# A change to a kernel

A Trainium2 kernel in raw Bass. Each change is traced through the code before it is run; then its result is given, and at the end why.

## The inputs

The reference program's inputs, by name, type and shape:

~~~text
L0_attn_x: float32 [4, 1024, 256]
L0_attn_Wq: float32 [256, 256]
L0_attn_bq: float32 [256]
L0_attn_Wk: float32 [256, 256]
L0_attn_bk: float32 [256]
L0_attn_Wv: float32 [256, 256]
L0_attn_bv: float32 [256]
L0_attn_W1: float32 [256, 256]
L0_attn_b1: float32 [256]
L0_attn_W2: float32 [1024, 256]
L0_attn_b2: float32 [1024]
L0_attn_W3: float32 [256, 1024]
L0_attn_b3: float32 [256]
L0_ffn_Wq: float32 [256, 256]
L0_ffn_Wk: float32 [256, 256]
L0_ffn_Wv: float32 [256, 256]
L0_ffn_Wo: float32 [256, 256]
L0_ffn_g1: float32 [256]
L0_ffn_b1: float32 [256]
L0_ffn_g2: float32 [256]
L0_ffn_b2: float32 [256]
L0_ffn_Wg: float32 [256, 8]
L0_ffn_W1: float32 [8, 256, 128]
L0_ffn_W2: float32 [8, 128, 256]
~~~

## The kernel

This version passes the check below. Parts that the changes do not touch are left out, as marked.

~~~python
from contextlib import ExitStack
import concourse.bass as bass
from concourse import mybir
ACT = mybir.ActivationFunctionType
ALU = mybir.AluOpType
AX = mybir.AxisListType
F32 = mybir.dt.float32
F32R = mybir.dt.float32r
BF16 = mybir.dt.bfloat16
U32 = mybir.dt.uint32
P = 128
B, S, D = 4, 1024, 256
HID = 1024
NH, DK = 16, 16
NE, EH = 8, 128
T = S // P
K = D // P
HALF = 512
C = S // HALF
TH = T // C
M2 = HID // P
LN_EPS = 1e-5
NORM_FLOOR = 1e-24
PARTS = 3
NPOS = 6
STACK = NPOS * DK
SHIFT_ROWS = 2
QUARTER = S // 4
HPI = 4
# ... lines 30 to 34 left out
        self.sem, self.per, self.credit = nc.alloc_semaphore(name), per, credit
    def at(self, b, n, more=0):
        n += self.credit
        assert n > 0
        return b * self.per + more + n
# ... lines 40 to 93 left out
        half = slice(TH * c, TH * c + TH)
# ... lines 95 to 101 left out
def three_products(pe, out, w, m, first, last):
    pe.matmul(out, w[0], m[0], start=first, stop=False)
    pe.matmul(out, w[0], m[1], start=False, stop=False)
    return pe.matmul(out, w[1], m[0], start=False, stop=last)
def cosine_block(nc, outer, ident, mhalf, x, x1, weights, b_qk, b_v, b_1, b_2, b_3):
    wqk, wv, w1, w2, w3 = weights
    with ExitStack() as ctx:
        def sb(name, shape, dt=F32):
            return ctx.enter_context(nc.sbuf_tensor(name, shape, dt))
        def signal(name, per, credit=0):
            return Signal(ctx, nc, name, per, credit)
# ... lines 113 to 116 left out
        qk = sb("qk", [P, T, 2 * D])
        x_res = qk[:, 0:T // 2, :].rearrange("p t (u d) -> p (t u) d", u=2)
        xn = qk[:, T // 2:T, :].rearrange("p t (u d) -> p (t u) d", u=2)
        xT = pair("xT", [P, K, S])
        qT = pair("qT", [P, K, S])
        kT = pair("kT", [P, K, S])
        v = pair("v", [P, T, D + 2])
        wide = pair("wide", [P, M2, HALF])
        oT = pair("oT", [P, K, HALF])
        h1T = pair("h1T", [P, K, HALF])
        f32 = sb("f32", [P, 2, HALF])
        v32 = f32[:, :, :].rearrange("p n (u d) -> p n u d", u=2)
        bqk_row = sb("bqk_row", [P, 2 * D])
        bv_row = sb("bv_row", [P, 2, D])
# ... lines 131 to 134 left out
        ssq = sb("ssq", [P, T, 2])
        ssq_floor = sb("ssq_floor", [P, T, 2])
        rnorm = sb("rnorm", [P, T, 2])
        rden = sb("rden", [P, T])
        banks = ctx.enter_context(nc.psum_tensor("banks", [P, 8, HALF], F32))
        X, Y = 0, 4
# ... lines 141 to 152 left out
        qk_biased = signal("qk_biased", T)
        squared = signal("squared", 2 * T, 2)
        floored = signal("floored", C)
        rnorm_ready = signal("rnorm_ready", C)
        q_scaled = signal("q_scaled", T)
# ... lines 158 to 164 stand in the diff
        NF = 2 * (T + K + M2)
# ... lines 166 to 179 left out
        CUT_P = [0, T]
        CUT_H1 = [2 * T, 2 * T + K + M2]
        CUT_H2 = [2 * T + K, 2 * T + 2 * K + M2]
# ... lines 183 to 203 left out
            def batch(b, last):
                if not last:
                    sp.wait_ge(x_normed.sem, x_normed.at(b, T))
                    load_x(b + 1)
                sp.wait_ge(qkT_ready.sem, qkT_ready.at(b, 4 * K))
                sp.dma_start(x_res, xb[b]).then_inc(xres_loaded.sem, 16)
                for c in range(C):
                    sp.wait_ge(x1_done.sem, x1_done.at(b, TH * c + TH))
                    sp.dma_start(x1b[b, :, TH * c:TH * c + TH, :], tok[:, TH * c:TH * c + TH, :])\
                        .then_inc(x1_stored[c].sem, 16)
# ... lines 214 to 220 left out
        def _(pool):
            for part, value in zip(v, (1.0, 0.0)):
                pool.memset(part[:, :, D:D + 2].bitcast(F32), value).then_inc(ones_set, 1)
            def batch(b, last):
                for c in range(C):
                    pool.wait_ge(floored.sem, floored.at(b, c + 1))
                    half = slice(TH * c, TH * c + TH)
# ... lines 228 to 233 stand in the diff
                for c in range(C):
                    ln_out.half_rstd(pool, b, c)
# ... lines 236 to 241 left out
        def _(act):
# ... lines 243 to 257 left out
            def hidden_1(b, c):
                for m in range(K):
                    n = CUT_H1[c] + m
                    make(b, n, ACT.Relu, bias=b1_col[:, m:m + 1])
                    cut_hi(b, n, h1T[0][:, m, :])
            def hidden_2(b, c):
                for m in range(M2):
# ... lines 265 to 272 stand in the diff
            with act.Fori(0, B) as b:
                for n in range(2 * K):
                    c, k = divmod(n, K)
                    act.wait_ge(xT_ready.sem, xT_ready.at(b, n + 1))
                    act.activation(xT[0][:, k, HALF * c:HALF * c + HALF], banks[:, X + n, :], ACT.Copy)\
                        .then_inc(xT_hi.sem, 1)
                for t in range(T):
                    act.wait_ge(qk_biased.sem, qk_biased.at(b, t + 1))
                    for u in range(2):
# ... lines 282 to 301 stand in the diff
                o_transposed_hi(b, 1)
# ... lines 303 to 305 left out
        def _(dve):
# ... lines 307 to 314 left out
            def attention_rows(b, c):
                for t in range(TH * c, TH * c + TH):
                    bank = banks[:, (Y, X)[c] + t % 4, :]
                    dve.wait_ge(o_ready.sem, o_ready.at(b, t + 1))
                    dve.reciprocal(rden[:, t:t + 1], bank[:, D:D + 1]).then_inc(den_inverted.sem, 1)
                    dve.wait_ge(den_inverted.sem, den_inverted.at(b, t + 1))
                    dve.tensor_scalar(tok[:, t, :], bank[:, 0:D], rden[:, t:t + 1], None, ALU.mult)\
                        .then_inc(o_done.sem, 1)
            def o_transposed_lo(b, c):
                for k in range(K):
# ... lines 325 to 332 stand in the diff
                    dve.wait_ge(h3_ready.sem, h3_ready.at(b, t + 1))
                    dve.tensor_tensor(tok[:, t, :], banks[:, (X, Y)[c] + t % 4, 0:D], b3_row[:, :], ALU.add)\
# ... lines 335 to 357 left out
            def x_transposed_lo(b):
                for n in range(2 * K):
                    c, k = divmod(n, K)
                    half = slice(HALF * c, HALF * c + HALF)
                    dve.wait_ge(xT_hi.sem, xT_hi.at(b, n + 1))
                    dve.tensor_tensor(xT[1][:, k, half], banks[:, X + n, :], xT[0][:, k, half].bitcast(F32),
                                      ALU.subtract).then_inc(xT_lo.sem, 1)
            def batch(b, last):
                for t in range(T):
                    if t == 0:
                        dve.wait_ge(x1_done.sem, x1_done.at(b, 0))
# ... lines 369 to 418 stand in the diff
                if not last:
                    x_transposed_lo(b + 1)
                block_output(b, 1)
            input_rows(0)
            x_transposed_lo(0)
            with dve.Fori(0, B - 1) as b:
                batch(b, False)
            batch(B - 1, True)
# ... lines 427 to 434 stand in the diff
                        pe.wait_ge(f32_done.sem, f32_done.at(b, n - 3))
                    if n == 0:
                        pe.wait_ge(v_biased.sem, v_biased.at(b, T // 2))
                    if kt == 0:
                        pe.wait_ge(qkT_lo.sem, qkT_lo.at(b, C * K + K * (c + 1)))
                    for k in range(K):
                        mm = three_products(pe, bank, [w[:, k, P * kt:P * kt + P] for w in kT],
                                            [m[:, k, HALF * c:HALF * c + HALF] for m in qT], k == 0, k == K - 1)
                    mm.then_inc(tile_ready.sem, 1)
            def attend(b, c):
# ... lines 445 to 451 stand in the diff
                        if t % TH == 0:
                            pe.wait_ge(lo_done.sem, lo_done.at(b, CUT_P[c] + kt + 1))
                        q = t % TH
                        mm = three_products(pe, bank, [w[:, kt, P * q:P * q + P] for w in wide],
# ... lines 456 to 505 left out
            with pe.Fori(0, B) as b:
# ... lines 507 to 515 left out
                for t in range(T):
# ... lines 517 to 520 left out
                    if t >= 4:
                        pe.wait_ge(qk_biased.sem, qk_biased.at(b, t - 3))
                    for k in range(K):
# ... lines 524 to 552 stand in the diff
                hidden_2(b, 0)
# ... lines 554 to 559 left out
def expert_block(nc, ident, mhalf, x1, out, weights, wg_in, cols):
    wqk, wv, wo, w1, w2 = weights
    with ExitStack() as ctx:
        def sb(name, shape, dt=F32):
            return ctx.enter_context(nc.sbuf_tensor(name, shape, dt))
        def signal(name, per, credit=0):
            return Signal(ctx, nc, name, per, credit)
# ... lines 567 to 570 left out
        xn = sb("xn", [P, T, D])
        cut = pair("cut", [P, NE * HALF])
        xT = [m[:, 0:K * S].rearrange("p (k s) -> p k s", k=K) for m in cut]
        oT = [m[:, K * S:2 * K * S].rearrange("p (k s) -> p k s", k=K) for m in cut]
        hidden = [m[:, :].rearrange("p (e s) -> p e s", e=NE) for m in cut]
# ... lines 576 to 581 left out
        parts = probs[:, 0:2 * K * PARTS, :].bitcast(BF16).rearrange("p (n a) s -> p n a s", a=PARTS)
# ... lines 583 to 587 left out
        early_inv = sb("early_inv", [EARLY * T, P])
# ... lines 589 to 594 stand in the diff
        neg = sb("neg", [T, 2, P])
        neg_hi = sb("neg_hi", [T, 2, P], BF16)
        neg_lo = sb("neg_lo", [T, 2, P], BF16)
        wg = sb("wg", [P, K, NE])
# ... lines 599 to 611 left out
        cwT = sb("cwT", [TH * NE, C, P])
        banks = ctx.enter_context(nc.psum_tensor("banks_b", [P, 8, HALF], F32))
        X, Y = 0, 4
        ST, PV = 4, 6
        q_dram = nc.dram_tensor("q_parts", [B, D, NPOS, S], BF16).ap()
        k_dram = nc.dram_tensor("k_parts", [B, D, NPOS, S], BF16).ap()
# ... lines 618 to 623 left out
        STEPS, STEP_GAP = 19, 6
# ... lines 625 to 627 left out
        taken = {eng: nc.alloc_semaphore(f"wait_taken_{eng}") for eng in ("sp", "pool", "dve", "pe")}
# ... lines 629 to 637 left out
        part1_done = signal("part1_done", NQ)
# ... lines 639 to 645 stand in the diff
        vh_ready = signal("vh_ready", NH)
# ... lines 647 to 667 left out
        x2_done = signal("x2_done", T)
        m_normed = signal("m_normed", T)
        xfT_ready = signal("xfT_ready", 2 * K)
        xf_done = signal("xf_done", 2 * K)
        xf_hi = signal("xf_hi", 2 * K)
        xf_lo = signal("xf_lo", 2 * K)
        gT_ready = signal("gT_ready", C)
        gT_copied = signal("gT_copied", C)
# ... lines 676 to 678 left out
        cwT_ready = signal("cwT_ready", C)
        cwT_copied = signal("cwT_copied", C)
        cw_row_loaded = signal("cw_row_loaded", 16 * C)
        cw_spread = signal("cw_spread", C)
        up_ready = signal("up_ready", C * NE)
        up_done = signal("up_done", C * NE, C * NE)
        up_hi = signal("up_hi", C * NE)
        up_lo = signal("up_lo", C * NE)
        down_ready = signal("down_ready", T)
        y_done = signal("y_done", T, T)
# ... lines 689 to 700 left out
        def _(sp):
# ... lines 702 to 704 left out
            def load_x1(b):
# ... lines 706 to 719 stand in the diff
                    sp.dma_start(stack[0:STACK, slot, :], rows[b, bass.ds(row, DK), :, :]
                                 .rearrange("r a s -> (r a) s")).then_inc(stack_loaded[slot].sem, 16)
            def heads(b, i, last):
# ... lines 723 to 725 left out
                        sp.sem_inc(taken["sp"], 1)
                        load_stack(b, j, i * HPI * DK + (HPI + j) * DK)
                    sp.wait_ge(o_copied.sem, o_copied.at(b, j + 1, i * HPI))
                    sp.sem_inc(taken["sp"], 1)
# ... lines 730 to 733 left out
                        sp.sem_inc(taken["sp"], 1)
# ... lines 735 to 738 left out
                        sp.sem_inc(taken["sp"], 1)
# ... lines 740 to 747 left out
                sp.sem_inc(taken["sp"], 1)
                sp.dma_start(early_den[:, :], o_dram[b, 0:EARLY, DK, :].rearrange("h (c s) -> h c s", c=T))\
                    .then_inc(early_loaded.sem, 16)
            def load_o(b, k):
# ... lines 752 to 755 left out
                sp.sem_inc(taken["sp"], 1)
                some = slice(NH // K * k, NH // K * (k + 1))
                sp.dma_start(o_num[:, k, :], o_dram[b, some, 0:DK, :]).then_inc(o_loaded.sem, 16)
                sp.dma_start(o_inv[:, k, :], inv_dram[b, some, :].rearrange("h (o s) -> h o s", o=1)
# ... lines 760 to 775 stand in the diff
                    load_x1(b + 1)
# ... lines 777 to 847 left out
            def batch(b, last):
                negate_max(b, 0, 0, T + 1)
                pool.wait_ge(v_copied.sem, v_copied.at(b, T // 2))
                head_values(b, 0, 0)
                with pool.Fori(0, NH // HPI - 1) as i:
                    heads(b, i, False)
                heads(b, NH // HPI - 1, True)
                if not last:
                    for c in range(C):
                        ln_z.half_rstd(pool, b + 1, c)
                for c in range(C):
                    normalise_o(b, 0, c)
                if not last:
                    for c in range(C):
                        ln_a.half_rstd(pool, b + 1, c)
                for c in range(C):
                    ln_m.half_rstd(pool, b, c)
                for c in range(C):
                    pool.wait_ge(cw_row_loaded.sem, cw_row_loaded.at(b, 16 * (c + 1)))
                    if c > 0:
                        pool.wait_ge(up_done.sem, up_done.at(b, NE * c))
                    pool.sem_inc(taken["pool"], 1)
                    pool.partition_broadcast(cw_all, cw_row[0:1, :], channels=P).then_inc(cw_spread.sem, 1)
                for c in range(C):
                    ln_o.half_rstd(pool, b, c)
# ... lines 873 to 879 left out
        def _(act):
# ... lines 881 to 894 left out
            def attention_hi(b, k):
                for c in range(C):
                    half = slice(HALF * c, HALF * c + HALF)
                    act.wait_ge(o_normed[k].sem, o_normed[k].at(b, c + 1))
                    act.activation(oT[0][:, k, half], o_num[:, k, half], ACT.Copy).then_inc(oT_hi.sem, 1)
            def heads(b, i, last):
                for j in range(HPI):
                    for n in range(NST):
                        exponential(b, i, j, n)
                        if n == C * LAG and j > 0:
                            copy_o(b, i, j - 1, last)
# ... lines 906 to 911 stand in the diff
                    act.wait_ge(xT_ready.sem, xT_ready.at(b, n + 1))
                    act.wait_ge(f_lo.sem, f_lo.at(b, n - 1))
                    act.activation(f32[:, n % 2, :], banks[:, X + n, :], ACT.Identity, bias=col["b1"][:, k:k + 1],
                                   scale=col["g1"][:, k:k + 1]).then_inc(f_done.sem, 1)
# ... lines 916 to 918 left out
                for n in range(NQ):
                    scale = DK ** -0.5 if n // C % 2 == 0 else 1.0
                    act.wait_ge(qk_ready.sem, qk_ready.at(b, n + 1))
                    half = slice(HALF * (n % C), HALF * (n % C) + HALF)
# ... lines 923 to 925 left out
                    act.activation(parts[:, n // C, 1, half], f32[:, n % 2, :], ACT.Copy).then_inc(part2_done.sem, 1)
                for n in range(T // 2):
                    act.wait_ge(v_ready.sem, v_ready.at(b, n + 1))
                    act.activation(v[:, 2 * n:2 * n + 2, :], banks[:, Y + n, :].rearrange("p (u d) -> p u d", u=2),
# ... lines 930 to 936 stand in the diff
                attention_hi(b, 1)
                for c in range(C):
# ... lines 939 to 958 stand in the diff
                dve.sem_inc(sig.sem, sig.credit)
# ... lines 960 to 1020 left out
            def second_residual(b, c):
                for t in range(TH * c, TH * c + TH):
                    dve.wait_ge(wo_ready.sem, wo_ready.at(b, t + 1))
                    dve.tensor_tensor(z[:, t, :], banks[:, (X, Y)[c] + t % 4, 0:D], z[:, t, :], ALU.add)\
                        .then_inc(x2_done.sem, 1)
                    dve.wait_ge(x2_done.sem, x2_done.at(b, t + 1))
                    ln_m.tile_stats(dve, b, t, z[:, t, :])
                ln_m.half_moments(dve, b, c)
            def expert_input(b, c):
                ln_m.wait_rstd(dve, b, c)
                for t in range(TH * c, TH * c + TH):
                    ln_m.normalise(dve, t, xn[:, t, :], z[:, t, :]).then_inc(m_normed.sem, 1)
            def expert_input_lo(b, c):
                for k in range(K):
                    dve.wait_ge(xf_hi.sem, xf_hi.at(b, K * c + k + 1))
                    dve.tensor_tensor(xfT[1][:, k, :], xf32[:, k, :], xfT[0][:, k, :].bitcast(F32), ALU.subtract)\
                        .then_inc(xf_lo.sem, 1)
            def choose_experts(b, c):
                half, done = slice(TH * c, TH * c + TH), STEPS * c
                def after(step):
# ... lines 1041 to 1047 stand in the diff
                dve.sem_inc(taken["dve"], 1)
                for t in range(TH * c, TH * c + TH):
# ... lines 1050 to 1066 left out
                for u in range(2):
                    step(dve.tensor_tensor(weighted[:, u, :, :], picked[:, u, :, :],
                                           share[:, half, u:u + 1].to_broadcast([P, TH, NE]), ALU.mult))
                after(18)
# ... lines 1071 to 1077 stand in the diff
                    e = n % NE
                    def lo(n):
                        dve.wait_ge(up_hi.sem, up_hi.at(b, n + 1))
                        dve.tensor_tensor(hidden[1][:, n % NE, :], f32[:, n % 2, :], hidden[0][:, n % NE, :]
                                          .bitcast(F32), ALU.subtract).then_inc(up_lo.sem, 1)
# ... lines 1083 to 1087 left out
                    dve.scalar_tensor_tensor(
                        out=f32[:, n % 2, :].rearrange("p (t s) -> p t s", t=TH),
                        in0=banks[:, X + n % 4, :].rearrange("p (t s) -> p t s", t=TH), scalar=0.0,
                        in1=weights[:, :, e, :], op0=ALU.max, op1=ALU.mult).then_inc(up_done.sem, 1)
                    if e > 0:
                        lo(n - 1)
                lo(NE * c + NE - 1)
# ... lines 1095 to 1102 stand in the diff
                ln_o.wait_rstd(dve, b, c)
                for t in range(TH * c, TH * c + TH):
                    ln_o.normalise(dve, t, xn[:, t, :], xn[:, t, :]).then_inc(y_normed.sem, 1)
                dve.wait_ge(res_loaded.sem, res_loaded.at(b, 16))
                for t in range(TH * c, TH * c + TH):
                    dve.wait_ge(y_normed.sem, y_normed.at(b, t + 1))
                    dve.tensor_tensor(xn[:, t, :], xn[:, t, :], x_res[:, t, :], ALU.add)\
# ... lines 1110 to 1122 stand in the diff
                        if n < 2:
# ... lines 1124 to 1126 left out
                        half = slice(HALF * (n % C), HALF * (n % C) + HALF)
# ... lines 1128 to 1155 left out
                    attention_lo(b, 1, c)
# ... lines 1157 to 1182 stand in the diff
        @block.tensor
        def _(pe):
            for sig in (pv_done,):
                pe.sem_inc(sig.sem, sig.credit)
            pe.wait_ge(prepared, 5)
            def max_tile(b, i, head, q, done):
                slot, pair_of = head % HPI, (done - 1) % 2
# ... lines 1190 to 1253 left out
            def expert_input(b, c):
                pe.wait_ge(x2_done.sem, x2_done.at(b, TH * (c + 1)))
                pe.wait_ge(m_normed.sem, m_normed.at(b, TH * (c + 1)))
                for k in range(K):
                    for q in range(TH):
                        mm = pe.transpose(banks[:, (X, Y)[c] + k, P * q:P * q + P],
                                          xn[:, TH * c + q, P * k:P * k + P], ident[:, :])
                    mm.then_inc(xfT_ready.sem, 1)
                pe.wait_ge(xf_done.sem, xf_done.at(b, K * (c + 1)))
                for k in range(K):
                    mm = pe.matmul(banks[0:NE, (X, Y)[c] + 2, :], wg[:, k, :], xf32[:, k, :], start=k == 0,
                                   stop=k == K - 1)
# ... lines 1266 to 1309 stand in the diff
                for n in range(2 * K):
                    c, k = divmod(n, K)
                    if n == 0:
                        pe.wait_ge(up_done.sem, up_done.at(b, 0))
# ... lines 1314 to 1352 left out
                pe.wait_ge(o_copied.sem, o_copied.at(b, NH))
# ... lines 1354 to 1369 stand in the diff
    with ExitStack() as ctx:
        ident = ctx.enter_context(nc.sbuf_tensor("ident", [P, P], F32))
        mhalf = ctx.enter_context(nc.sbuf_tensor("minus_half", [P, 2 * T], F32))
        def rows(w):
# ... lines 1374 to 1376 left out
        with nc.cleanup_on_exit(), ExitStack() as inner:
            wqk, wv, w1 = (pair(inner, n, [P, K, w]) for n, w in (("wqk", 2 * D), ("wv", D), ("w1", D)))
# ... lines 1379 to 1412 left out
~~~

## The check

Each version is built for the chip and then run in the instruction-level simulator with its race detector on. The run must end, and the outputs must be finite and agree with the reference within bounds. A version can fail by a data race, a semaphore race, a deadlock, NaN or inf, wrong values, a read of memory that it has not written, or a refusal by the build. The simulator fills memory that was never written with NaN and refuses most reads of bytes that still belong to an earlier tile.

## Change 1, to the kernel above

~~~diff
--- before.py
+++ after.py
@@ -158,7 +158,8 @@
         v_ready = signal("v_ready", T // 2)
         v_biased = signal("v_biased", T // 2)
         v_hi = signal("v_hi", T // 2)
-        v_lo = signal("v_lo", T // 2)
+        v_lo = signal("v_lo", T // 4)
+        v_lo_rest = signal("v_lo_rest", T // 4)
         qkT_ready = signal("qkT_ready", 4 * K)
         qkT_hi = signal("qkT_hi", 4 * K)
         qkT_lo = signal("qkT_lo", 4 * K)
@@ -228,6 +229,11 @@
                     pool.tensor_tensor(rnorm[:, half, :], ssq_floor[:, half, :],
                                        mhalf[:, 0:2 * TH].rearrange("p (t u) -> p t u", u=2),
                                        ALU.pow).then_inc(rnorm_ready.sem, 1)
+                for n in range(T // 4, T // 2):
+                    two = slice(2 * n, 2 * n + 2)
+                    pool.wait_ge(v_hi.sem, v_hi.at(b, n + 1))
+                    pool.tensor_tensor(v[1][:, two, 0:D], v32[:, n % 2, :, :], v[0][:, two, 0:D].bitcast(F32),
+                                       ALU.subtract).then_inc(v_lo_rest.sem, 1)
                 if not last:
                     for c in range(C):
                         ln_in.half_rstd(pool, b + 1, c)
@@ -265,8 +271,24 @@
                     n = CUT_H2[c] + m
                     make(b, n, ACT.Relu, bias=b2_col[:, m:m + 1])
                     cut_hi(b, n, wide[0][:, m, :])
-            def probabilities(b, c):
-                for kt in range(T):
+            def scale_q(b, c):
+                act.wait_ge(rnorm_ready.sem, rnorm_ready.at(b, c + 1))
+                act.wait_ge(squared.sem, squared.at(b, 2 * TH * (c + 1)))
+                for t in range(TH * c, TH * c + TH):
+                    act.activation(qk[:, t, 0:D], qk[:, t, 0:D], ACT.Copy, scale=rnorm[:, t, 0:1])\
+                        .then_inc(q_scaled.sem, 1)
+            def values_hi(b, n):
+                act.wait_ge(v_biased.sem, v_biased.at(b, n + 1))
+                act.activation(v[0][:, 2 * n:2 * n + 2, 0:D], v32[:, n % 2, :, :], ACT.Copy).then_inc(v_hi.sem, 1)
+            def qk_transposed_hi(b, tiles):
+                for n in tiles:
+                    which, c, k = 1 - n // (C * K), n // K % 2, n % K
+                    act.wait_ge(qkT_ready.sem, qkT_ready.at(b, n + 1))
+                    dst = (qT, kT)[which][0]
+                    act.activation(dst[:, k, HALF * c:HALF * c + HALF], banks[:, Y + n % 4, :], ACT.Copy)\
+                        .then_inc(qkT_hi.sem, 1)
+            def probabilities(b, c, tiles):
+                for kt in tiles:
                     n = CUT_P[c] + kt
                     make(b, n, ACT.Exp, scale=rnorm[:, kt, 1:2])
                     cut_hi(b, n, wide[0][:, kt, :])
@@ -282,20 +304,21 @@
                         act.wait_ge(squared.sem, squared.at(b, 2 * t + u - 1))
                         act.activation(squares[:, u, :], qk[:, t, D * u:D * u + D], ACT.Square,
                                        accum_out=ssq[:, t, u:u + 1]).then_inc(squared.sem, 1)
-                for n in range(T // 2):
-                    act.wait_ge(v_biased.sem, v_biased.at(b, n + 1))
-                    act.activation(v[0][:, 2 * n:2 * n + 2, 0:D], v32[:, n % 2, :, :], ACT.Copy)\
-                        .then_inc(v_hi.sem, 1)
-                for n in range(4 * K):
-                    which, c, k = 1 - n // (C * K), n // K % 2, n % K
-                    act.wait_ge(qkT_ready.sem, qkT_ready.at(b, n + 1))
-                    dst = (qT, kT)[which][0]
-                    act.activation(dst[:, k, HALF * c:HALF * c + HALF], banks[:, Y + n % 4, :], ACT.Copy)\
-                        .then_inc(qkT_hi.sem, 1)
+                values_hi(b, 0)
+                qk_transposed_hi(b, range(2 * K))
+                values_hi(b, 1)
+                scale_q(b, 0)
+                values_hi(b, 2)
+                qk_transposed_hi(b, range(2 * K, 3 * K))
+                values_hi(b, 3)
+                scale_q(b, 1)
                 act.wait_ge(rnorm_ready.sem, rnorm_ready.at(b, C))
-                act.wait_ge(v_lo.sem, v_lo.at(b, T // 2))
-                probabilities(b, 0)
-                probabilities(b, 1)
+                act.wait_ge(v_lo.sem, v_lo.at(b, T // 4))
+                act.wait_ge(v_lo_rest.sem, v_lo_rest.at(b, T // 4))
+                probabilities(b, 0, range(T // 2))
+                qk_transposed_hi(b, range(3 * K, 4 * K))
+                probabilities(b, 0, range(T // 2, T))
+                probabilities(b, 1, range(T))
                 o_transposed_hi(b, 0)
                 hidden_1(b, 0)
                 hidden_2(b, 0)
@@ -325,8 +348,31 @@
                     dve.wait_ge(oT_hi.sem, oT_hi.at(b, K * c + k + 1))
                     dve.tensor_tensor(oT[1][:, k, :], banks[:, Y + k, :], oT[0][:, k, :].bitcast(F32),
                                       ALU.subtract).then_inc(oT_lo.sem, 1)
-            def cut_many(b, first, many, dst):
-                for m in range(many):
+            def values_biased(b, n):
+                dve.wait_ge(v_ready.sem, v_ready.at(b, n + 1))
+                if n >= 2:
+                    dve.wait_ge(v_lo.sem, v_lo.at(b, n - 1))
+                dve.tensor_tensor(v32[:, n % 2, :, :], banks[:, X + n, :].rearrange("p (u d) -> p u d", u=2),
+                                  bv_row[:, :, :], ALU.add).then_inc(v_biased.sem, 1)
+            def values_lo(b, n):
+                two = slice(2 * n, 2 * n + 2)
+                dve.wait_ge(v_hi.sem, v_hi.at(b, n + 1))
+                dve.tensor_tensor(v[1][:, two, 0:D], v32[:, n % 2, :, :], v[0][:, two, 0:D].bitcast(F32),
+                                  ALU.subtract).then_inc(v_lo.sem, 1)
+            def floor_norms(b, c):
+                half = slice(TH * c, TH * c + TH)
+                dve.wait_ge(squared.sem, squared.at(b, 2 * TH * (c + 1)))
+                dve.tensor_scalar(ssq_floor[:, half, :], ssq[:, half, :], NORM_FLOOR, None, ALU.max)\
+                    .then_inc(floored.sem, 1)
+            def qk_transposed_lo(b, n):
+                which, c, k = 1 - n // (C * K), n // K % 2, n % K
+                half = slice(HALF * c, HALF * c + HALF)
+                dst = (qT, kT)[which]
+                dve.wait_ge(qkT_hi.sem, qkT_hi.at(b, n + 1))
+                dve.tensor_tensor(dst[1][:, k, half], banks[:, Y + n % 4, :], dst[0][:, k, half].bitcast(F32),
+                                  ALU.subtract).then_inc(qkT_lo.sem, 1)
+            def cut_many(b, first, tiles, dst):
+                for m in tiles:
                     cut_lo(b, first + m, dst[0][:, m, :], dst[1][:, m, :])
             def mlp_rows(b, c, tiles):
                 for t in tiles:
@@ -369,50 +415,40 @@
                     dve.wait_ge(qk_ready.sem, qk_ready.at(b, t + 1))
                     dve.tensor_tensor(qk[:, t, :], banks[:, Y + t % 4, :], bqk_row[:, :], ALU.add)\
                         .then_inc(qk_biased.sem, 1)
-                for n in range(T // 2):
-                    dve.wait_ge(v_ready.sem, v_ready.at(b, n + 1))
-                    dve.tensor_tensor(v32[:, n % 2, :, :],
-                                      banks[:, X + n, :].rearrange("p (u d) -> p u d", u=2), bv_row[:, :, :],
-                                      ALU.add).then_inc(v_biased.sem, 1)
-                    dve.wait_ge(v_hi.sem, v_hi.at(b, n + 1))
-                    dve.tensor_tensor(v[1][:, 2 * n:2 * n + 2, 0:D], v32[:, n % 2, :, :],
-                                      v[0][:, 2 * n:2 * n + 2, 0:D].bitcast(F32), ALU.subtract)\
-                        .then_inc(v_lo.sem, 1)
-                    if n < C:
-                        c, half = n, slice(TH * n, TH * n + TH)
-                        dve.wait_ge(squared.sem, squared.at(b, 2 * TH * (c + 1)))
-                        dve.tensor_scalar(ssq_floor[:, half, :], ssq[:, half, :], NORM_FLOOR, None, ALU.max)\
-                            .then_inc(floored.sem, 1)
-                for n in range(4 * K):
-                    if n in (K, 2 * K):
-                        c = n // K - 1
-                        dve.wait_ge(rnorm_ready.sem, rnorm_ready.at(b, c + 1))
-                        for t in range(TH * c, TH * c + TH):
-                            dve.tensor_scalar(qk[:, t, 0:D], qk[:, t, 0:D], rnorm[:, t, 0:1], None, ALU.mult)\
-                                .then_inc(q_scaled.sem, 1)
-                    which, c, k = 1 - n // (C * K), n // K % 2, n % K
-                    half = slice(HALF * c, HALF * c + HALF)
-                    dst = (qT, kT)[which]
-                    dve.wait_ge(qkT_hi.sem, qkT_hi.at(b, n + 1))
-                    dve.tensor_tensor(dst[1][:, k, half], banks[:, Y + n % 4, :], dst[0][:, k, half].bitcast(F32),
-                                      ALU.subtract).then_inc(qkT_lo.sem, 1)
-                cut_many(b, CUT_P[0], T, wide)
+                values_biased(b, 0)
+                floor_norms(b, 0)
+                floor_norms(b, 1)
+                values_lo(b, 0)
+                qk_transposed_lo(b, 0)
+                qk_transposed_lo(b, 1)
+                values_biased(b, 1)
+                qk_transposed_lo(b, 2)
+                values_biased(b, 2)
+                qk_transposed_lo(b, 3)
+                values_lo(b, 1)
+                values_biased(b, 3)
+                for n in range(2 * K, 3 * K):
+                    qk_transposed_lo(b, n)
+                cut_many(b, CUT_P[0], range(T // 2), wide)
+                for n in range(3 * K, 4 * K):
+                    qk_transposed_lo(b, n)
+                cut_many(b, CUT_P[0], range(T // 2, T), wide)
                 for c in range(C):
                     dve.wait_ge(x1_stored[c].sem, x1_stored[c].at(b, 0))
                 attention_rows(b, 0)
-                cut_many(b, CUT_P[1], T, wide)
+                cut_many(b, CUT_P[1], range(T), wide)
                 o_transposed_lo(b, 0)
-                cut_many(b, CUT_H1[0], K, h1T)
+                cut_many(b, CUT_H1[0], range(K), h1T)
                 if not last:
                     input_rows(b + 1)
                 attention_rows(b, 1)
-                cut_many(b, CUT_H2[0], M2, wide)
+                cut_many(b, CUT_H2[0], range(M2), wide)
                 o_transposed_lo(b, 1)
                 mlp_rows(b, 0, (0, 1))
-                cut_many(b, CUT_H1[1], K, h1T)
+                cut_many(b, CUT_H1[1], range(K), h1T)
                 mlp_rows(b, 0, (2, 3))
                 ln_out.half_moments(dve, b, 0)
-                cut_many(b, CUT_H2[1], M2, wide)
+                cut_many(b, CUT_H2[1], range(M2), wide)
                 block_output(b, 0)
                 mlp_rows(b, 1, range(TH, T))
                 ln_out.half_moments(dve, b, 1)
@@ -427,8 +463,29 @@
         @block.tensor
         def _(pe):
             pe.wait_ge(ones_set, 2)
-            def scores(b, c):
-                for kt in range(T):
+            def values(b, n):
+                for u in range(2):
+                    t = 2 * n + u
+                    for k in range(K):
+                        mm = three_products(pe, banks[:, X + n, D * u:D * u + D],
+                                            [w[:, k, P * t:P * t + P] for w in xT], [m[:, k, :] for m in wv],
+                                            k == 0, k == K - 1)
+                mm.then_inc(v_ready.sem, 1)
+            def transpose_qk(b, tiles):
+                for n in tiles:
+                    which, c, k = 1 - n // (C * K), n // K % 2, n % K
+                    if n == 0:
+                        pe.wait_ge(qk_biased.sem, qk_biased.at(b, T))
+                    if which == 0:
+                        pe.wait_ge(q_scaled.sem, q_scaled.at(b, TH * (c + 1)))
+                    if n >= 4:
+                        pe.wait_ge(qkT_lo.sem, qkT_lo.at(b, n - 3))
+                    for q in range(TH):
+                        mm = pe.transpose(banks[:, Y + n % 4, P * q:P * q + P],
+                                          qk[:, TH * c + q, D * which + P * k:D * which + P * k + P], ident[:, :])
+                    mm.then_inc(qkT_ready.sem, 1)
+            def scores(b, c, tiles):
+                for kt in tiles:
                     n = CUT_P[c] + kt
                     bank = banks[:, bank_of(n), :]
                     if n >= 4:
@@ -445,7 +502,9 @@
                 for t in range(TH * c, TH * c + TH):
                     bank = banks[:, (Y, X)[c] + t % 4, 0:D + 2]
                     if t == 0:
-                        pe.wait_ge(v_lo.sem, v_lo.at(b, T // 2))
+                        pe.wait_ge(v_lo.sem, v_lo.at(b, T // 4))
+                        pe.wait_ge(v_lo_rest.sem, v_lo_rest.at(b, T // 4))
+                        pe.wait_ge(qkT_lo.sem, qkT_lo.at(b, 4 * K))
                     if t == TH:
                         pe.wait_ge(f32_done.sem, f32_done.at(b, 2 * T))
                     for kt in range(T):
@@ -524,29 +583,16 @@
                         mm = three_products(pe, banks[:, Y + t % 4, :], [w[:, k, P * t:P * t + P] for w in xT],
                                             [m[:, k, :] for m in wqk], k == 0, k == K - 1)
                     mm.then_inc(qk_ready.sem, 1)
-                for n in range(T // 2):
-                    for u in range(2):
-                        t = 2 * n + u
-                        for k in range(K):
-                            mm = three_products(pe, banks[:, X + n, D * u:D * u + D],
-                                                [w[:, k, P * t:P * t + P] for w in xT],
-                                                [m[:, k, :] for m in wv], k == 0, k == K - 1)
-                    mm.then_inc(v_ready.sem, 1)
-                for n in range(4 * K):
-                    which, c, k = 1 - n // (C * K), n // K % 2, n % K
-                    if n == 0:
-                        pe.wait_ge(qk_biased.sem, qk_biased.at(b, T))
-                    if which == 0:
-                        pe.wait_ge(q_scaled.sem, q_scaled.at(b, TH * (c + 1)))
-                    if n >= 4:
-                        pe.wait_ge(qkT_lo.sem, qkT_lo.at(b, n - 3))
-                    for q in range(TH):
-                        mm = pe.transpose(banks[:, Y + n % 4, P * q:P * q + P],
-                                          qk[:, TH * c + q, D * which + P * k:D * which + P * k + P], ident[:, :])
-                    mm.then_inc(qkT_ready.sem, 1)
-                scores(b, 0)
+                values(b, 0)
+                transpose_qk(b, range(2 * K))
+                for n in range(1, T // 2):
+                    values(b, n)
+                transpose_qk(b, range(2 * K, 3 * K))
+                scores(b, 0, range(T // 2))
+                transpose_qk(b, range(3 * K, 4 * K))
+                scores(b, 0, range(T // 2, T))
                 attend(b, 0)
-                scores(b, 1)
+                scores(b, 1, range(T))
                 transpose_o(b, 0)
                 hidden_1(b, 0)
                 attend(b, 1)
@@ -589,6 +635,7 @@
         o_num = sb("o_num", [P, K, S])
         o_inv = sb("o_inv", [P, K, S])
         xf32 = o_num[:, 0, :].rearrange("p (k s) -> p k s", k=K)
+        gT = o_num[0:NE, 1, :].rearrange("p (c s) -> p c s", c=C)
         x_res = o_inv[:, :, :].rearrange("p k (t d) -> p (k t) d", d=D)
         xfT = pair("xfT", [P, K, HALF])
         maxima = sb("maxima", [P, 2, T])
@@ -639,7 +686,7 @@
         rest_done = signal("rest_done", NQ)
         part2_done = signal("part2_done", NQ)
         part3_done = signal("part3_done", NQ)
-        parts_stored = signal("parts_stored", 16 * 3 * 2 * K)
+        parts_stored = signal("parts_stored", 16 * 3 * 2 * (K + 1))
         z_copied = signal("z_copied", 1)
         v_ready = signal("b_v_ready", T // 2)
         v_copied = signal("v_copied", T // 2)
@@ -706,14 +753,16 @@
                 for c in range(C):
                     sp.dma_start(z_next[:, TH * c:TH * c + TH, :], x1b[b, :, TH * c:TH * c + TH, :])\
                         .then_inc(x1_loaded[c].sem, 16)
-            def store_parts(b, m, which):
-                own = parts[:, 2 * m + which, :, :]
+            def store_parts(b, m, which, rows):
+                own = parts[rows, 2 * m + which, :, :]
+                many_rows = rows.stop - rows.start
                 sources = ((own, own[:, 0:2, :], own[:, 0:1, :]) if which else
-                           (own[:, 0:1, :].to_broadcast([P, 3, S]), own[:, 1:2, :].to_broadcast([P, 2, S]),
-                            own[:, 2:3, :]))
+                           (own[:, 0:1, :].to_broadcast([many_rows, 3, S]),
+                            own[:, 1:2, :].to_broadcast([many_rows, 2, S]), own[:, 2:3, :]))
                 sp.wait_ge(part3_done.sem, part3_done.at(b, (2 * m + which + 1) * C))
                 for first, many, src in zip((0, 3, 5), (3, 2, 1), sources):
-                    sp.dma_start((q_dram, k_dram)[which][b, P * m:P * m + P, first:first + many, :], src)\
+                    sp.dma_start((q_dram, k_dram)[which][b, P * m + rows.start:P * m + rows.stop,
+                                                         first:first + many, :], src)\
                         .then_inc(parts_stored.sem, 16)
             def load_stack(b, slot, row):
                 for stack, rows in ((q_stack, q_dram), (k_stack, k_dram)):
@@ -760,16 +809,21 @@
                              .to_broadcast([NH // K, DK, S]))\
                     .then_inc(o_loaded.sem, 16)
             def batch(b, last):
-                for m in range(K):
+                for which in range(2):
+                    store_parts(b, 0, which, slice(0, 2 * DK))
+                sp.wait_ge(parts_stored.sem, parts_stored.at(b, 16 * 3 * 2))
+                sp.sem_inc(taken["sp"], 1)
+                for slot in range(2):
+                    load_stack(b, slot, slot * DK)
+                for which in range(2):
+                    store_parts(b, 0, which, slice(2 * DK, P))
+                for m in range(1, K):
                     for which in range(2):
-                        store_parts(b, m, which)
-                    if m == 0:
-                        sp.wait_ge(parts_stored.sem, parts_stored.at(b, 16 * 3 * 2))
-                        sp.sem_inc(taken["sp"], 1)
-                        for slot in range(HPI):
-                            load_stack(b, slot, slot * DK)
-                sp.wait_ge(parts_stored.sem, parts_stored.at(b, 16 * 3 * 2 * K))
+                        store_parts(b, m, which, slice(0, P))
+                sp.wait_ge(parts_stored.sem, parts_stored.at(b, 16 * 3 * 2 * (K + 1)))
                 sp.sem_inc(taken["sp"], 1)
+                for slot in range(2, HPI):
+                    load_stack(b, slot, slot * DK)
                 if not last:
                     sp.wait_ge(z_copied.sem, z_copied.at(b, 1))
                     sp.sem_inc(taken["sp"], 1)
@@ -906,6 +960,14 @@
                         if last and j == HPI - 1 and n == 7:
                             attention_hi(b, 0)
                 copy_o(b, i, HPI - 1, last)
+            def expert_input_hi(b, c):
+                for k in range(K):
+                    act.wait_ge(xf_done.sem, xf_done.at(b, K * c + k + 1))
+                    act.activation(xfT[0][:, k, :], xf32[:, k, :], ACT.Copy).then_inc(xf_hi.sem, 1)
+            def expert_hidden_hi(b, c):
+                for n in range(NE * c, NE * c + NE):
+                    act.wait_ge(up_done.sem, up_done.at(b, n + 1))
+                    act.activation(hidden[0][:, n % NE, :], f32[:, n % 2, :], ACT.Copy).then_inc(up_hi.sem, 1)
             with act.Fori(0, B) as b:
                 for n in range(2 * K):
                     c, k = divmod(n, K)
@@ -930,7 +992,7 @@
                                    ACT.Copy).then_inc(v_copied.sem, 1)
                 act.wait_ge(y_done.sem, y_done.at(b, 0))
                 act.activation(z[:, :, :], z_next[:, :, :], ACT.Copy).then_inc(z_copied.sem, 1)
-                act.wait_ge(parts_stored.sem, parts_stored.at(b, 16 * 3 * 2 * K))
+                act.wait_ge(parts_stored.sem, parts_stored.at(b, 16 * 3 * 2 * (K + 1)))
                 with act.Fori(0, NH // HPI - 1) as i:
                     heads(b, i, False)
                 heads(b, NH // HPI - 1, True)
@@ -939,20 +1001,21 @@
                     for k in range(K):
                         n = K * c + k
                         act.wait_ge(xfT_ready.sem, xfT_ready.at(b, n + 1))
+                        if c > 0:
+                            act.wait_ge(xf_lo.sem, xf_lo.at(b, K * c))
                         act.activation(xf32[:, k, :], banks[:, (X, Y)[c] + k, :], ACT.Identity,
                                        bias=col["b2"][:, k:k + 1], scale=col["g2"][:, k:k + 1]).then_inc(xf_done.sem, 1)
-                        act.wait_ge(xf_done.sem, xf_done.at(b, n + 1))
-                        act.activation(xfT[0][:, k, :], xf32[:, k, :], ACT.Copy).then_inc(xf_hi.sem, 1)
+                    if c == 0:
+                        expert_input_hi(b, 0)
                     act.wait_ge(gT_ready.sem, gT_ready.at(b, c + 1))
-                    if c > 0:
-                        act.wait_ge(up_lo.sem, up_lo.at(b, NE * c))
-                    act.activation(f32[0:NE, c, :], banks[0:NE, (X, Y)[c] + 2, :], ACT.Copy).then_inc(gT_copied.sem, 1)
+                    act.activation(gT[:, c, :], banks[0:NE, (X, Y)[c] + 2, :], ACT.Copy).then_inc(gT_copied.sem, 1)
                     act.wait_ge(choose.sem, choose.at(b, STEPS * c + STEP_GAP))
                     act.activation(gap_exp[:, TH * c:TH * c + TH], gap[:, TH * c:TH * c + TH], ACT.Exp)\
                         .then_inc(gap_exp_done.sem, 1)
-                    for n in range(NE * c, NE * c + NE):
-                        act.wait_ge(up_done.sem, up_done.at(b, n + 1))
-                        act.activation(hidden[0][:, n % NE, :], f32[:, n % 2, :], ACT.Copy).then_inc(up_hi.sem, 1)
+                expert_hidden_hi(b, 0)
+                act.wait_ge(up_ready.sem, up_ready.at(b, NE))
+                expert_input_hi(b, 1)
+                expert_hidden_hi(b, 1)
         @block.vector
         def _(dve):
             for sig in (f_lo, max_read, up_done, y_done, *inv_stored):
@@ -1041,7 +1104,7 @@
                     dve.wait_ge(choose.sem, choose.at(b, done + step))
                 def step(instruction):
                     instruction.then_inc(choose.sem, 1)
-                bank = banks[:, X + 3, 0:TH * NE].rearrange("p (t e) -> p t e", e=NE)
+                bank = banks[:, Y + 3, 0:TH * NE].rearrange("p (t e) -> p t e", e=NE)
                 dve.wait_ge(gate_ready.sem, gate_ready.at(b, c + 1))
                 step(dve.tensor_copy(gate[:, half, :], bank))
                 after(1)
@@ -1071,7 +1134,7 @@
                 step(dve.tensor_tensor(cw[:, half, :], weighted[:, 0, :, :], weighted[:, 1, :, :], ALU.add))
             def weights_out(b, c):
                 dve.wait_ge(cwT_ready.sem, cwT_ready.at(b, c + 1))
-                dve.tensor_copy(cwT[:, c, :], banks[0:TH * NE, X + 3, P:2 * P]).then_inc(cwT_copied.sem, 1)
+                dve.tensor_copy(cwT[:, c, :], banks[0:TH * NE, Y + 3, P:2 * P]).then_inc(cwT_copied.sem, 1)
             def expert_hidden(b, c):
                 weights = cw_all.rearrange("p (t e s) -> p t e s", t=TH, e=NE)
                 for n in range(NE * c, NE * c + NE):
@@ -1095,8 +1158,8 @@
             def block_rows(b, tiles):
                 for t in tiles:
                     dve.wait_ge(down_ready.sem, down_ready.at(b, t + 1))
-                    dve.tensor_tensor(xn[:, t, :], banks[:, Y + t % 4, 0:D], z[:, t, :], ALU.add)\
-                        .then_inc(y_done.sem, 1)
+                    dve.tensor_tensor(xn[:, t, :], banks[:, (X, Y)[t // TH] + t % 4, 0:D], z[:, t, :],
+                                      ALU.add).then_inc(y_done.sem, 1)
                     dve.wait_ge(y_done.sem, y_done.at(b, t + 1))
                     ln_o.tile_stats(dve, b, t, xn[:, t, :])
             def block_output(b, c):
@@ -1110,13 +1173,14 @@
                         .then_inc(out_done.sem, 1)
             for sig in out_stored:
                 dve.sem_inc(sig.sem, sig.credit)
-            def batch(b, last):
+            def x_transposed_lo(b):
                 for n in range(2 * K):
                     c, k = divmod(n, K)
                     half = slice(HALF * c, HALF * c + HALF)
                     dve.wait_ge(f_hi.sem, f_hi.at(b, n + 1))
                     dve.tensor_tensor(xT[1][:, k, half], f32[:, n % 2, :], xT[0][:, k, half].bitcast(F32),
                                       ALU.subtract).then_inc(f_lo.sem, 1)
+            def batch(b, last):
                 for n in range(NQ + 1):
                     if n < NQ:
                         scale = DK ** -0.5 if n // C % 2 == 0 else 1.0
@@ -1157,26 +1221,27 @@
                 for c in range(C):
                     dve.wait_ge(out_stored[c].sem, out_stored[c].at(b, 0))
                 second_residual(b, 0)
+                second_residual(b, 1)
                 expert_input(b, 0)
-                second_residual(b, 1)
+                expert_input(b, 1)
                 expert_input_lo(b, 0)
-                choose_experts(b, 0)
-                weights_out(b, 0)
-                expert_input(b, 1)
+                for c in range(C):
+                    choose_experts(b, c)
+                    weights_out(b, c)
                 expert_hidden(b, 0)
                 expert_input_lo(b, 1)
-                choose_experts(b, 1)
-                block_rows(b, (0, 1))
-                weights_out(b, 1)
-                block_rows(b, (2, 3))
+                block_rows(b, range(TH))
                 ln_o.half_moments(dve, b, 0)
                 expert_hidden(b, 1)
                 block_output(b, 0)
                 block_rows(b, range(TH, T))
                 ln_o.half_moments(dve, b, 1)
+                if not last:
+                    x_transposed_lo(b + 1)
                 block_output(b, 1)
             input_moments(0)
             input_rows(0)
+            x_transposed_lo(0)
             with dve.Fori(0, B - 1) as b:
                 batch(b, False)
             batch(B - 1, True)
@@ -1266,44 +1331,46 @@
                 mm.then_inc(gT_ready.sem, 1)
             def gate_rows(b, c):
                 pe.wait_ge(gT_copied.sem, gT_copied.at(b, c + 1))
-                if c > 0:
-                    pe.wait_ge(up_done.sem, up_done.at(b, NE * c))
+                if c == 0:
+                    pe.wait_ge(x2_done.sem, x2_done.at(b, T))
                 pe.sem_inc(taken["pe"], 1)
                 for q in range(TH):
-                    mm = pe.transpose(banks[:, X + 3, NE * q:NE * q + NE], f32[0:NE, c, P * q:P * q + P],
+                    mm = pe.transpose(banks[:, Y + 3, NE * q:NE * q + NE], gT[:, c, P * q:P * q + P],
                                       ident[0:NE, 0:NE])
                 mm.then_inc(gate_ready.sem, 1)
             def weight_columns(b, c):
                 pe.wait_ge(choose.sem, choose.at(b, STEPS * (c + 1)))
-                pe.transpose(banks[0:TH * NE, X + 3, P:2 * P],
+                pe.transpose(banks[0:TH * NE, Y + 3, P:2 * P],
                              cw[:, TH * c:TH * c + TH, :].rearrange("p t e -> p (t e)"), ident[:, :])\
                     .then_inc(cwT_ready.sem, 1)
-            def experts_up(b, c):
-                for n in range(NE * c, NE * c + NE):
-                    e = n % NE
+            def experts_up(b, c, experts):
+                for e in experts:
+                    n = NE * c + e
                     if e == 0:
                         pe.wait_ge(xf_lo.sem, xf_lo.at(b, K * (c + 1)))
-                        pe.wait_ge(gT_copied.sem, gT_copied.at(b, c + 1))
-                    if e == 3:
-                        pe.wait_ge(cwT_copied.sem, cwT_copied.at(b, c + 1))
+                    if e == 2 and c == 0:
+                        pe.wait_ge(gT_copied.sem, gT_copied.at(b, 1))
                     if e >= 4:
                         pe.wait_ge(up_done.sem, up_done.at(b, n - 3))
+                    elif c > 0:
+                        pe.wait_ge(y_done.sem, y_done.at(b, e + 1))
                     for k in range(K):
                         mm = three_products(pe, banks[:, X + e % 4, :], [w[:, k, EH * e:EH * e + EH] for w in w1],
                                             [m[:, k, :] for m in xfT], k == 0, k == K - 1)
                     mm.then_inc(up_ready.sem, 1)
-            def experts_down(b, c, tiles):
-                for t in tiles:
+            def experts_down(b, c):
+                for t in range(TH * c, TH * c + TH):
                     q = t % TH
-                    if q == 0:
+                    if c == 0:
+                        pe.wait_ge(up_done.sem, up_done.at(b, NE - TH + q + 1))
+                    elif q == 0:
+                        pe.wait_ge(xf_done.sem, xf_done.at(b, K * C))
                         pe.wait_ge(gT_copied.sem, gT_copied.at(b, C))
-                        pe.wait_ge(xf_lo.sem, xf_lo.at(b, K * C))
-                        if c > 0:
-                            pe.wait_ge(y_done.sem, y_done.at(b, TH * c))
+                        pe.wait_ge(cwT_copied.sem, cwT_copied.at(b, C))
                     for e in range(NE):
                         if q == 0:
                             pe.wait_ge(up_lo.sem, up_lo.at(b, NE * c + e + 1))
-                        mm = three_products(pe, banks[:, Y + q, 0:D], [h[:, e, P * q:P * q + P] for h in hidden],
+                        mm = three_products(pe, banks[:, (X, Y)[c] + q, 0:D], [h[:, e, P * q:P * q + P] for h in hidden],
                                             [w[:, e, :] for w in w2], e == 0, e == NE - 1)
                     mm.then_inc(down_ready.sem, 1)
             with pe.Fori(0, B) as b:
@@ -1354,16 +1421,18 @@
                 project_attention(b, 0)
                 project_attention(b, 1)
                 expert_input(b, 0)
+                experts_up(b, 0, (0,))
                 gate_rows(b, 0)
+                experts_up(b, 0, (1, 2))
                 weight_columns(b, 0)
-                experts_up(b, 0)
                 expert_input(b, 1)
+                experts_up(b, 0, (3,))
                 gate_rows(b, 1)
-                experts_down(b, 0, (0, 1))
                 weight_columns(b, 1)
-                experts_down(b, 0, (2, 3))
-                experts_up(b, 1)
-                experts_down(b, 1, range(TH, T))
+                experts_up(b, 0, range(4, NE))
+                experts_down(b, 0)
+                experts_up(b, 1, range(NE))
+                experts_down(b, 1)
 def build(nc, a, out):
     x = a["x"]
     x1 = nc.dram_tensor("x1_rows", [B, S, D], F32).ap()
~~~

### Trace

1. Hunks in order.
- Cosine signals: `v_lo` goes from 4 to 2 per batch; `v_lo_rest` (2) is new.
- Cosine Pool: the low parts of V for n=2,3 move here (v32, v[1]).
- Cosine ACT: `scale_q` takes over the in-place scaling of qk; `values_hi`, `qk_transposed_hi` and `probabilities` are interleaved.
- Cosine DVE: the remaining work is split into helpers and reordered.
- Cosine PE: `values`, `transpose_qk` and `scores` are split; `attend` gains waits.
- Expert buffers: `gT` is laid over `o_num[0:NE, 1, :]`; `parts_stored` becomes 288 per batch.
- Expert SP: parts are stored by row groups; stacks 0,1 load first and 2,3 later.
- Expert ACT: `xfT[0]` for half 1 is delayed; gT leaves f32.
- Expert DVE: the gate bank moves to Y+3, `block_rows` reads X for half 0, `x_transposed_lo(b+1)` is hoisted, and the expert steps are reordered.
- Expert PE: `gate_rows`, `weight_columns`, `experts_up`, `experts_down` and their waits are rearranged.

2. V low parts. `values_biased` n=2 refills v32[0] after `v_lo.at(b,1)`; n=3 refills v32[1] after `v_lo.at(b,2)`. Both counts come from `values_lo(0)` and `values_lo(1)`. Could f32 be reused while Pool still reads it? ACT waits `v_lo_rest.at(b, T // 4)` before `probabilities`, and the next batch's DVE writes follow ACT through the cuts. For v[1], the chain v_ready, v_biased, v_hi puts Pool's write after the previous `attend` on PE. Pool's operands are all in SBUF, which is legal for it.

3. Cosine deadlock question. PE runs values 0, transposes 0..3 (no `qkT_lo` wait below n=4), values 1..3, transposes 4,5, scores 0..3, transposes 6,7, scores 4..7. DVE needs v_ready 2 only after qk_lo 0,1, which transposes 0,1 and ACT feed. Transpose 4 needs q_scaled 4, which ACT issues before `values_hi(2)`. `scale_q(0)` needs rnorm_ready 1, and DVE floors both halves after `values_biased(0)`. Transpose 6 needs qkT_lo 3 and q_scaled 8, both produced before the probabilities. DVE cuts 0..3, then qk_lo 6,7, matching ACT's order. The orders are compatible.

4. Scores for c=0, kt=0 wait for qkT_lo 6: kT is n=0..3 and qT half 0 is n=4,5, so 6 is enough. Transposes 6,7 use Y+2 and Y+3. `bank_of` is left out, but the n=0 score waits for `v_biased` of the X banks. `attend` for c=0 writes Y and now waits qkT_lo 8. In-place scaling touches columns 0:D while the K transposes read D:2D. SP overwrites qk only after qkT_ready 8, which follows q_scaled 8.

5. Parts. The DMAs number 3·2 for rows 0:32, 3·2 for 32:128 and 3·2 for m=1: 18·16=288, equal to 16·3·2·3. The wait for 96 comes when exactly six DMAs have been issued. Slots 0,1 read rows 0..31; slots 2,3 read rows 32..63 after 288. ACT overwrites probs only after 288. Shapes [32,3,S] and [96,3,S] agree with the broadcasts.

6. gT and xf32. gT has 8 partitions by 2·512 values. Its first write follows gT_ready 1, hence x2_done, hence DVE's reads of o_num. xf32 half 1 is written after gT_ready 1 (PE has read half 0) and xf_lo 2 (DVE has read it). `xfT[0]` half 1 waits up_ready 8, and `xfT[1]` waits xf_hi 4 behind that.

7. Hoisted `x_transposed_lo(b + 1)`. xT lies over hidden. DVE writes after f_hi, ACT's f_hi follows xT_ready, and PE transposes after `experts_down(b, 1)`; the Trainium skill on TensorE says matmuls complete in program order. The X banks are guarded by `up_done.at(b, 0)`. No `input_rows(b+1)` stands in the printed tail of `batch`, so it must lie earlier, in left-out lines; its waits cannot be checked.

8. Banks in the expert tail. `experts_down` half 0 writes X+q after up_done 5+q, the last read of that bank. `experts_up` half 1 writes X+e after y_done e+1. Up e=2 waits gT_copied 1 for X+2. Half 1 of down waits xf_done 4, gT_copied 2 and cwT_copied 2 for Y. These close.

9. Bank Y+3 is shared by gates (columns 0:32) and cwT (columns 128:256). PE runs `gate_rows(0)`, `experts_up(0,(1,2))`, `weight_columns(0)`, `expert_input(1)`, `experts_up(0,(3,))`, `gate_rows(1)`. After cwT_ready 1, DVE reads `banks[0:TH * NE, Y + 3, P:2 * P]` and raises cwT_copied 1. Does `gate_rows(1)` wait for that read?
- `expert_input(1)` waits x2_done 8, m_normed 8 and xf_done 4. The first two are DVE work before `choose_experts(0)`; xf_done 4 comes from ACT, which waited xf_lo 2, gT_ready 1 and choose 6, all before the copy.
- `experts_up` e=3, c=0 has no wait.
- `gate_rows(1)` waits only gT_copied 2, from ACT after gT_ready 2. The x2_done wait is for c=0 only.

No chain contains cwT_copied 1. The removed lines held one: `if e == 3: pe.wait_ge(cwT_copied.sem, ...)`, plus up_done 8 for c>0. Now PE may write Y+3 on all 128 partitions while DVE reads partitions 0..31 of the same bank. The bytes are disjoint, but the Trainium skill on PSUM says TensorE and VectorE on one bank and quadrant collide even at disjoint columns.

10. A second lost order: old `weights_out(1)` followed `expert_hidden(0)`, which consumed Pool's broadcast of half 0. It now precedes it, so SP may refill the single `cw_row` during Pool's read unless SP waits for cw_spread. Those SP lines are left out, so this stays open.

11. Expert progress: DVE chooses both halves, then runs hidden(0), lo(1), block_rows(0..3) and hidden(1). PE has gate_rows(1) and weight_columns(1) before up e≥4, and ACT has both gap exponentials before hidden_hi(0). No cycle appears.

12. The forecast rests on step 9: the half 1 gate transposes write Y+3 with nothing ordering them after DVE's half 0 cwT copy. In practice the copy would usually finish earlier, so values should stay right; an order-based bank check should report it. Doubt remains over how the detector treats disjoint columns. Step 10 points to the same class.

Verdict before the run: it fails with a data race (chance of passing: 30 in 100).

### Result

The version failed with a data race.

~~~text
PsumBankConflict: PSUM bank conflict (core 0): PE WRITE(banks_b) and the earlier DVE READ(banks_b) both use PSUM bank 7, partitions 0-31, and nothing orders them: the earlier instruction is DVE instruction #953 and engine PE is only synchronized with DVE instructions through #952.
Prior Instruction I-5397 : DVE TensorCopy wait:S[cwT_ready]>=R[DVE_tmp_5333] out=[dt.float32@cwT_set:[[256, 32], [1, 128]]] in=[dt.float32@banks_b_set+3712:[[4096, 32], [1, 128]]]  update:S[cwT_copied]++1
Current Instruction I-7794 :  PE Matmult out=[dt.float32@banks_b_set+3584:[[4096, 128], [1, 8]]] in=[dt.float32@ident_set:[[128, 8], [1, 8]], dt.float32@o_num_set+1536:[[2048, 8], [1, 128]]] start_tensor_calc=True stop_tensor_calc=True is_transpose=True tile_size=(32, 128) tile_position=(0, 0) 
~~~

## Trying a fix

Step 9 found this. Bank 7 is `Y + 3`; I-5397 is DVE's half 0 `weights_out` copy (column 128, 32 partitions), raising `cwT_copied`. I-7794 is the half 1 transpose in `gate_rows`, from `gT`. PE knows DVE only through #952, one short of the copy #953. The missing wait belongs before those transposes.

~~~diff
--- before.py
+++ after.py
@@ -1334,4 +1334,6 @@
                 if c == 0:
                     pe.wait_ge(x2_done.sem, x2_done.at(b, T))
+                else:
+                    pe.wait_ge(cwT_copied.sem, cwT_copied.at(b, c))
                 pe.sem_inc(taken["pe"], 1)
                 for q in range(TH):
~~~

For half 1 the wait asks for `cwT_copied` 1, raised by the very copy in the message. That copy needs only `weight_columns(b, 0)`, which PE has issued, and DVE waits for the second gates afterwards, so no cycle forms. The later increment follows the first on DVE. The main risk is the open `cw_row` order of step 10, which rests on left-out SP lines and may have been hidden by this fault. Chance of passing: 80 in 100.

The patched version passed the check.

The pass confirms that the `cwT_copied` wait closes the reported pair; the patched version was not run on a chip. The patch cures the fault at the second write and keeps the rest of the change. It gives up only the chance for the half 1 gate transposes, and the PE work behind them, to start before the half 0 copy ends.

## Why change 1 failed

The deciding rule is in the message: two engines use one PSUM bank and the same quadrant of partitions, and nothing orders them; the Trainium skill's PSUM page says of the chip that two engines that access one bank and quadrant at the same time collide even at disjoint columns. Before the change the shared bank was X + 3. There `experts_up(b, 0)` stood before `gate_rows(b, 1)` and waited for `cwT_copied`, and `gate_rows` also waited for `up_done` 8. On a chip an overlap in time raises `PSUM_COLLISION` and can corrupt the read; whether these two overlap there is not run.

The trace in hindsight. The forecast before the run was right, and step 9 decided it.

Step 6 is false in "`xfT[1]` waits xf_hi 4": its first write for half 1, k=0, waits for `xf_hi` 3 and only k=1 waits for 4. Both still stand behind `up_ready` 8, so its conclusion holds.

Step 10 rested on left-out SP lines. The patched version keeps that order, and its run reported no race on `cw_row`, so that doubt closes for the simulator. Step 7's left-out `input_rows(b+1)` closes the same way.

Step 12's "the copy would usually finish earlier" was a guess, not run. Its doubt about disjoint columns is settled: the checker reports them.

To carry over. When waits are removed or PE work is reordered around a PSUM bank that several results share, list for each later PE write the last read or write of the same bank and quadrants by each other engine, whatever its columns, and find the wait that covers that access itself rather than the instruction before it.
